# A change to a kernel

A Trainium2 kernel in Tile for eight cores. Each change is traced through the code before it is run; then its result is given, and at the end why.

## The inputs

From the reference program:

~~~python
kernel_name = 'mk_adj_ffn_d2_adj_r2_130863'
~~~

The reference program's inputs, by name, type and shape, before any split over the cores:

~~~text
x: bfloat16 [128, 128, 128]
adj: bfloat16 [128, 128, 128]
L0_gnn_W_w: bfloat16 [128, 128]
L0_gnn_W_b: bfloat16 [128]
L0_gnn_a_w: bfloat16 [256]
L0_gnn_a_b: bfloat16 [1]
L0_ffn_ln_w: bfloat16 [128]
L0_ffn_ln_b: bfloat16 [128]
L0_ffn_W: bfloat16 [128, 128]
L0_ffn_b: bfloat16 [128]
L1_gnn_weight: bfloat16 [256, 128]
L1_gnn_bias: bfloat16 [128]
L1_ffn_Wr: bfloat16 [128, 8]
L1_ffn_br: bfloat16 [8]
L1_ffn_ln_g: bfloat16 [8, 128]
L1_ffn_ln_b: bfloat16 [8, 128]
L1_ffn_W1: bfloat16 [8, 128, 512]
L1_ffn_b1: bfloat16 [8, 512]
L1_ffn_W2: bfloat16 [8, 512, 128]
L1_ffn_b2: bfloat16 [8, 128]
~~~

## The kernel

This version passes the check below. Lines that stand in the diff are not repeated here, as marked.

~~~python
from concourse import mybir
from concourse.masks import make_identity
F32 = mybir.dt.float32
F16 = mybir.dt.float16
BF = mybir.dt.bfloat16
A = mybir.AluOpType
F = mybir.ActivationFunctionType
ET = mybir.EngineType
X_AX = mybir.AxisListType.X
NG = 16
GPG = 4
NGRP = NG // GPG
T = GPG * 128
PC = 2 * GPG
N_IT = 30
EPS = 1e-5
PERIOD = 5820
SCHED = (
    {"mm": 763, "tanh": 1227, "acc": 1854, "silu": 2346, "s1": 3316, "sq": 2973, "msq": 3995, "s2": 3458, "v": 4198, "pow": 4400, "tr": 5563, "sn": 6035, "bias": 4407},
    {"mm": 2424, "tanh": 2887, "acc": 3600, "silu": 4064, "s1": 4691, "sq": 4691, "msq": 5239, "s2": 5155, "v": 5494, "pow": 5696, "tr": 6850, "sn": 7513, "bias": 5297},
    {"mm": 3050, "tanh": 3513, "acc": 4140, "silu": 4604, "s1": 5830, "sq": 5571, "msq": 6169, "s2": 6240, "v": 6579, "pow": 6781, "tr": 7940, "sn": 8404, "bias": 8510},
    {"mm": 4848, "tanh": 5346, "acc": 5973, "silu": 6437, "s1": 7116, "sq": 7064, "msq": 7529, "s2": 7528, "v": 7895, "pow": 8097, "tr": 9687, "sn": 10151, "bias": 7258},
)
def input_shard_spec():
    return {
        "x": (("core_a", "core_b", "hbm"), None, None),
        "adj": (("core_a", "core_b", "hbm"), None, None),
    }
def kernel(tc, ins, outs):
    nc = tc.nc
    out = outs[0]
    with (
        tc.sbuf_pool(name="const", bufs=1) as cp,
        tc.sbuf_pool(name="big", bufs=1) as bp,
        tc.sbuf_pool(name="work", bufs=6) as wp,
        tc.sbuf_pool(name="small", bufs=8) as sp,
        tc.psum_pool(name="pr", bufs=2) as pr,
    ):
        py_cm = tc.psum_pool(name="py", bufs=1)
        py = py_cm.__enter__()
# ... lines 41 to 46 stand in the diff
            t = cp.tile(shape, BF, name="l_" + name)
            eng.dma_start(out=t[:], in_=ap)
            return t
        for g in range(NGRP):
            gs = slice(g * GPG, (g + 1) * GPG)
            nc.sync.dma_start(out=xb[:, gs, :], in_=ins["x"][gs, :, :].rearrange("g n d -> n g d"))
            nc.sync.dma_start(out=ab[:, gs, :], in_=ins["adj"][gs, :, :].rearrange("g n d -> n g d"))
        q = nc.scalar
# ... lines 55 to 60 stand in the diff
        fb = load(q, "fb", [128, 1], ins["L0_ffn_b"][:].rearrange("(p o) -> p o", o=1))
        q = nc.sync
        lng = load(q, "lng", [128, 8], ins["L1_ffn_ln_g"][:, :].rearrange("e d -> d e"))
        lnb = load(q, "lnb", [128, 8], ins["L1_ffn_ln_b"][:, :].rearrange("e d -> d e"))
        w1 = load(q, "w1", [128, 8, 512], ins["L1_ffn_W1"][:, :, :].rearrange("e d h -> d e h"))
        b1r = load(q, "b1r", [1, 8 * 512], ins["L1_ffn_b1"][:, :].flatten().rearrange("(o p) -> o p", o=1))
        gw = load(q, "gw", [128, 2, 128], ins["L1_gnn_weight"][:, :].rearrange("(k d) f -> d k f", k=2))
        wr = load(q, "wr", [128, 8], ins["L1_ffn_Wr"][:, :])
        br_bc = load(q, "br", [128, 8], ins["L1_ffn_br"][:].partition_broadcast(128))
        w2 = load(q, "w2", [128, 8, 4, 128], ins["L1_ffn_W2"][:, :, :].rearrange("e (c h) d -> h e c d", c=4))
        gbrow = cp.tile([128, 128], BF, name="gbrow")
        nc.gpsimd.memset(gbrow[:], 0.0)
        q.dma_start(out=gbrow[0:1, :], in_=ins["L1_gnn_bias"][:].rearrange("(o p) -> o p", o=1))
        b2sel = cp.tile([PC * 8, PC, 128], BF, name="b2sel")
# ... lines 75 to 82 stand in the diff
        nc.vector.tensor_copy(idh[:], id32[:])
        id001 = cp.tile([128, 128], F16, name="id001")
        nc.vector.tensor_scalar(id001[:], id32[:], 0.01, None, A.mult)
        cmh = cp.tile([128, 128], F16, name="cmh")
        nc.vector.tensor_scalar(cmh[:], id32[:], -1.0 / 128, None, A.add)
        def const(name, shape, dt, val):
            t = cp.tile(shape, dt, name=name)
            nc.gpsimd.memset(t[:], val)
            return t
        meanh = const("meanh", [128, 1], F16, 1.0 / 128)
        meanb = const("meanb", [128, 1], BF, 1.0 / 128)
        mhalf = const("mhalf", [128, PC], F32, -0.5)
        onesh = const("onesh", [128, T], F16, 1.0)
        onesb = const("onesb", [1, 128], BF, 1.0 / 128)
        Y = [py.tile([128, T], F32, name="Y%d" % g) for g in range(NGRP)]
        def centre_free(src, name):
            m = cp.tile([128, 1], F32, name=name + "m")
            nc.vector.tensor_reduce(m[:], src, X_AX, A.add)
            nc.vector.tensor_scalar(m[:], m[:], -1.0 / 128, None, A.mult)
# ... lines 102 to 124 stand in the diff
            nc.vector.tensor_tensor(fbias[:], fbias[:], fb[:], A.add)
            p = pr.tile([128, T], F32, name="PR")
            nc.tensor.matmul(p[:, 0:128], wlc[:], id32[:], start=True, stop=True)
            nc.tensor.matmul(p[0:1, 128:256], fbias[:], id32[:], start=True, stop=True)
            nc.scalar.copy(ffn_w[:], p[:, 0:128])
            nc.scalar.copy(fbrow[0:1, :], p[0:1, 128:256])
        gnn_w = cp.tile([128, 256], F16, name="gnn_w")
        wrh = cp.tile([128, 8], F16, name="wrh")
        def prep_gnn():
            p = pr.tile([128, T], F32, name="PR")
            nc.tensor.matmul(p[:, 0:256], cmh[:], gw[:].rearrange("p k f -> p (k f)"), start=True, stop=True)
            nc.tensor.matmul(p[:, 256:264], cmh[:], wr[:], start=True, stop=True)
            nc.scalar.copy(gnn_w[:], p[:, 0:256])
            nc.scalar.copy(wrh[:], p[:, 256:264])
        w1h = cp.tile([128, 8, 512], F16, name="w1h")
        lsub = cp.tile([128, 8], F32, name="lsub")
        lngf = cp.tile([128, 8], F32, name="lngf")
        me = cp.tile([128, 8, 128], F16, name="me")
        def prep_me():
# ... lines 144 to 151 stand in the diff
            nc.tensor.matmul(p[:], onesb[:], b1r[:, e * 512:(e + 1) * 512], start=False, stop=True)
            evac(e, w1h[:, e, :], p[:])
        def evac(which, dst, src):
            if which % 2 == 0:
                nc.scalar.copy(dst, src)
            else:
                nc.vector.tensor_copy(dst, src)
        def pow_half(v, dtype, n=GPG):
            r = sp.tile([128, n], dtype, name="rs%d" % n + str(dtype))
            nc.gpsimd.tensor_tensor(r[:], v, mhalf[:, 0:n], A.pow)
            return r
        def chunk(ap, c):
            return ap[:, c * 128:(c + 1) * 128]
        def comb(ap, j):
            return ap.rearrange("p (i j) -> p j i", j=GPG)[:, j, :]
        def bcast(r16):
            rb = pr.tile([128, T], F16, name="PR")
            for c in range(GPG):
                nc.tensor.transpose(chunk(rb[:], c), r16[:, c:c + 1].to_broadcast([128, 128]), idh[:])
            return rb
        def scale(sT, rb):
            sn = wp.tile([128, T], F16, name="sn")
            nc.vector.tensor_tensor(sn[:], sT, rb[:], A.mult)
# ... lines 175 to 286 stand in the diff
        def f_mm(g, it):
            nc.tensor.matmul(Y[g][:, :], cmh[:] if it == 0 else ffn_w[:], sn_of[g][:], start=(it == 0), stop=True)
        def f_tanh(g, it):
            st = st_of[g] = {}
            st["t"] = wp.tile([128, T], F16, name="t")
            nc.scalar.activation(st["t"][:], Y[g][:, :], F.Tanh)
        def f_acc(g, it):
            nc.tensor.matmul(Y[g][:, :], id001[:], st_of[g]["t"][:], start=False, stop=True, skip_group_check=True)
        def f_silu(g, it):
            s = st_of[g]["s"] = wp.tile([128, T], F16, name="s")
            nc.scalar.activation(s[:], Y[g][:, :], F.Silu)
        def f_s1(g, it):
            s = st_of[g]["s"]
            q = st_of[g]["q1"] = pq.tile([128, 128], F32, name="Q1")
            for c in range(GPG):
                nc.tensor.matmul(q[:, c:c + 1], chunk(s, c), meanh[:], start=True, stop=True)
        def f_msq(g, it):
            m = st_of[g]["msq"] = sp.tile([128, GPG], F32, name="msq")
            nc.scalar.activation(m[:], st_of[g]["q1"][:, 0:GPG], F.Square)
        def f_sq(g, it):
            s = st_of[g]["s"]
            q = st_of[g]["sq"] = wp.tile([128, T], BF, name="sq")
            nc.vector.tensor_tensor(q[:], s[:], s[:], A.mult)
        def f_s2(g, it):
            sq = st_of[g]["sq"]
            q = st_of[g]["q2"] = pq.tile([128, 128], F32, name="Q2")
            for c in range(GPG):
                nc.tensor.matmul(q[:, c:c + 1], chunk(sq, c), meanb[:], start=True, stop=True)
        def f_v(g, it):
            st = st_of[g]
            v = st["v"] = sp.tile([128, GPG], F32, name="v")
            nc.vector.scalar_tensor_tensor(v[:], st["q2"][:, 0:GPG], EPS, st["msq"][:], op0=A.add, op1=A.subtract)
        def f_pow(g, it):
            st_of[g]["r"] = pow_half(st_of[g]["v"][:], F16)
        def f_tr(g, it):
            st_of[g]["rb"] = bcast(st_of[g]["r"])
        def f_sn(g, it):
# ... lines 324 to 468 stand in the diff
        ph = ph_cm.__enter__()
        hs_of = {}
        every = [bp.tile([128, 8, T], BF, name="every%d" % g) for g in range(NGRP)]
        outv = out[:, :, :].rearrange("a n d -> (a n d)").rearrange("(r g p f) -> g p r f", r=8, g=NGRP, p=128)
        def up(g, e):
            hs_of[(g, e)] = []
            for k in range(2):
                hp = ph.tile([128, 2, T], F32, name="hp")
                for j in range(2):
                    hc = 2 * k + j
                    nc.tensor.matmul(hp[:, j, :], w1h[:, e, hc * 128:(hc + 1) * 128], xc_of[g][:], start=True, stop=True)
                h = wp.tile([128, 2, T], F16, name="h")
                nc.scalar.activation(h[:], hp[:], F.Gelu)
                hs_of[(g, e)].append(h)
        def down(g, e):
            hs = hs_of.pop((g, e))
            if e == 0:
                residual(g)
            yp = pr.tile([128, GPG, 128], F32, name="PR")
            for j in range(GPG):
                for hc in range(4):
                    nc.tensor.matmul(yp[:, j, :], chunk(hs[hc // 2][:, hc % 2, :], j), w2[:, e, hc, :], start=(hc == 0), stop=(hc == 3))
            dst = X
            if e == 7:
                dst = bp.tile([128, GPG, 128], BF, name="mine%d" % g)
            for j in range(GPG):
                k = g * GPG + j
                nc.vector.scalar_tensor_tensor(dst[:, j if e == 7 else k, :], yp[:, j, :], gate_of[g // 2][:, (g % 2) * GPG + j, e:e + 1], X[:, k, :], op0=A.mult, op1=A.add)
            return dst
        def send(g, mine):
            with tc.collective(replica_groups=[list(range(8))], shared_outs=[every[g][:]], sems=1) as cc:
                (recv,) = cc.sems
                cc.remote_dma_broadcast_einops(every[g][:], mine[:].rearrange("p j d -> p (j d)"), remote_sem=recv, repeat="R p f -> S p R f")
                cc.wait_inc(recv, 16, acquire=[every[g][:]])
            nc.sync.dma_start(out=outv[g], in_=every[g][:])
# ... lines 504 to 511 stand in the diff
                dst = down(*u)
                if u[1] == 7:
                    send(u[0], dst)
        ph_cm.__exit__(None, None, None)
~~~

## The check

Each version is built for the chip and then run in the instruction-level simulator with its race detector on. The run must end, and the outputs must be finite and agree with the reference within bounds. A version can fail by a data race, a semaphore race, a deadlock, NaN or inf, wrong values, a read of memory that it has not written, or a refusal by the build. The simulator fills memory that was never written with NaN and refuses most reads of bytes that still belong to an earlier tile. Tile gives a tile its slot at its first write; tiles of one tag take their slots in the order in which the code first writes them, while other ready work may be reordered; a deadlock over slots is found when the kernel is built.

## Change 1, to the kernel above

~~~diff
--- before.py
+++ after.py
@@ -41,6 +41,8 @@
         pq_cm = tc.psum_pool(name="pq", bufs=1)
         pq = pq_cm.__enter__()
         everything = {ET.PE, ET.Activation, ET.DVE, ET.Pool}
+        id32 = cp.tile([128, 128], F32, name="id32")
+        make_identity(nc, id32[:])
         xb = bp.tile([128, NG, 128], BF, name="xb")
         ab = bp.tile([128, NG, 128], BF, name="ab")
         def load(eng, name, shape, ap):
@@ -55,6 +57,7 @@
         ww = load(q, "ww", [128, 128], ins["L0_gnn_W_w"][:, :])
         a2 = load(q, "a2", [128, 1], ins["L0_gnn_a_w"][128:256].rearrange("(p o) -> p o", o=1))
         wb = load(q, "wb", [128, 1], ins["L0_gnn_W_b"][:].rearrange("(p o) -> p o", o=1))
+        q = nc.sync
         fw = load(q, "fw", [128, 128], ins["L0_ffn_W"][:, :])
         flw = load(q, "flw", [128, 128], ins["L0_ffn_ln_w"][:].partition_broadcast(128))
         flb = load(q, "flb", [128, 128], ins["L0_ffn_ln_b"][:].partition_broadcast(128))
@@ -75,8 +78,6 @@
         nc.gpsimd.memset(b2sel[:], 0.0)
         for c in range(PC):
             q.dma_start(out=b2sel[8 * c:8 * c + 8, c, :], in_=ins["L1_ffn_b2"][:, :])
-        id32 = cp.tile([128, 128], F32, name="id32")
-        make_identity(nc, id32[:])
         idb = cp.tile([128, 128], BF, name="idb")
         nc.vector.tensor_copy(idb[:], id32[:])
         idh = cp.tile([128, 128], F16, name="idh")
@@ -102,23 +103,24 @@
             o = cp.tile([128, 128], F32, name=name)
             nc.vector.tensor_scalar(o[:], src, m[:, 0:1], None, A.add)
             return o
-        wc = centre_free(ww[:], "wc")
-        a2f = cp.tile([128, 1], F32, name="a2f")
-        nc.vector.tensor_copy(a2f[:], a2[:])
-        nc.tensor.matmul(Y[0][:, 0:128], wc[:], id32[:], start=True, stop=True)
-        nc.tensor.matmul(Y[0][:, 128:129], wc[:], a2f[:], start=True, stop=True)
         gat_w = cp.tile([128, 129], F16, name="gat_w")
-        nc.vector.tensor_copy(gat_w[:], Y[0][:, 0:129])
         wbf = cp.tile([128, 1], F32, name="wbf")
-        nc.vector.tensor_copy(wbf[:], wb[:])
+        def prep_gat():
+            wc = centre_free(ww[:], "wc")
+            a2f = cp.tile([128, 1], F32, name="a2f")
+            nc.vector.tensor_copy(a2f[:], a2[:])
+            nc.vector.tensor_copy(wbf[:], wb[:])
+            nc.tensor.matmul(Y[3][:, 0:128], wc[:], id32[:], start=True, stop=True)
+            nc.tensor.matmul(Y[3][:, 128:129], wc[:], a2f[:], start=True, stop=True)
+            nc.vector.tensor_copy(gat_w[:], Y[3][:, 0:129])
         ffn_w = cp.tile([128, 128], F16, name="ffn_w")
         fbrow = cp.tile([128, 128], F16, name="fbrow")
         nc.gpsimd.memset(fbrow[:], 0.0)
-        wl = cp.tile([128, 128], F32, name="wl")
-        nc.gpsimd.tensor_tensor(wl[:], fw[:], flw[:], A.mult)
-        wlb = cp.tile([128, 128], F32, name="wlb")
-        nc.gpsimd.tensor_tensor(wlb[:], fw[:], flb[:], A.mult)
         def prep_ffn():
+            wl = cp.tile([128, 128], F32, name="wl")
+            nc.gpsimd.tensor_tensor(wl[:], fw[:], flw[:], A.mult)
+            wlb = cp.tile([128, 128], F32, name="wlb")
+            nc.gpsimd.tensor_tensor(wlb[:], fw[:], flb[:], A.mult)
             wlc = centre_free(wl[:], "wlc")
             fbias = cp.tile([128, 1], F32, name="fbias")
             nc.vector.tensor_reduce(fbias[:], wlb[:], X_AX, A.add)
@@ -144,8 +146,8 @@
             nc.gpsimd.tensor_copy(lngf[:], lng[:])
             nc.gpsimd.tensor_tensor(lsub[:], lnb[:], lng[:], A.subtract)
             nc.gpsimd.tensor_scalar(lsub[:], lsub[:], 1.0 / 128, None, A.mult)
-            for e in range(8):
-                nc.gpsimd.tensor_scalar(me[:, e, :], id32[:], lngf[:, e:e + 1], lsub[:, e:e + 1], A.mult, A.add)
+        def prep_me1(e):
+            nc.gpsimd.tensor_scalar(me[:, e, :], id32[:], lngf[:, e:e + 1], lsub[:, e:e + 1], A.mult, A.add)
         def prep_expert(e):
             p = pr.tile([128, T], F32, name="PR")
             nc.tensor.matmul(p[:], me[:, e, :], w1[:, e, :], start=True, stop=False)
@@ -175,112 +177,115 @@
             return sn
         def per_chunk(ap, w):
             return ap.rearrange("p (c o) -> p c o", o=1).to_broadcast([128, ap.shape[1], w])
-        def pair_var(st, srcs, pick=chunk, extra=None, extra2=None):
-            def a():
-                st["sq"] = []
-                for sT in srcs():
-                    sq = wp.tile([128, T], BF, name="sq")
-                    nc.vector.tensor_tensor(sq[:], sT, sT, A.mult)
-                    st["sq"].append(sq)
-                q = st["q1"] = pq.tile([128, 128], F32, name="Q1")
-                for i, sT in enumerate(srcs()):
-                    for c in range(GPG):
-                        k = i * GPG + c
-                        nc.tensor.matmul(q[:, k:k + 1], pick(sT, c), meanh[:], start=True, stop=True)
-                        if extra is not None:
-                            extra(q, k, pick(sT, c))
-            def b():
-                m = st["msq"] = sp.tile([128, PC], F32, name="pmsq")
-                nc.scalar.activation(m[:], st["q1"][:, 0:PC], F.Square)
-                if extra2 is not None:
-                    extra2()
+        events = []
+        def at(t, fn, *args):
+            events.append((t, len(events), fn, args))
+        def seq(t, *items):
+            for dt, fn in items:
+                at(t, fn)
+                t += dt
+            return t
+        def var_steps(st, src, pick=chunk, logits=None):
+            def sq():
+                st["sq"] = wp.tile([128, T], BF, name="sq")
+                nc.vector.tensor_tensor(st["sq"][:], src, src, A.mult)
+            def s1():
+                q = pq.tile([128, 128], F32, name="Q1")
+                for c in range(GPG):
+                    nc.tensor.matmul(q[:, c:c + 1], pick(src, c), meanh[:], start=True, stop=True)
+                if logits is not None:
+                    logits[0](q)
+                m = st["msq"] = sp.tile([128, GPG], F32, name="msq")
+                nc.scalar.activation(m[:], q[:, 0:GPG], F.Square)
+                if logits is not None:
+                    logits[1](q)
+            def s2():
                 q = st["q2"] = pq.tile([128, 128], F32, name="Q2")
-                for i, sq in enumerate(st["sq"]):
-                    for c in range(GPG):
-                        k = i * GPG + c
-                        nc.tensor.matmul(q[:, k:k + 1], pick(sq[:], c), meanb[:], start=True, stop=True)
-            def c():
-                d = st["d"] = sp.tile([128, PC], F32, name="d0")
-                nc.vector.tensor_tensor(d[:], st["q2"][:, 0:PC], st["msq"][:], A.subtract)
-            return [a, b, c]
-        def clamp_pow(st, key, eps, dtype):
-            v = sp.tile([128, PC], F32, name="v" + key)
+                for c in range(GPG):
+                    nc.tensor.matmul(q[:, c:c + 1], pick(st["sq"][:], c), meanb[:], start=True, stop=True)
+            def d():
+                st["d"] = sp.tile([128, GPG], F32, name="d0")
+                nc.vector.tensor_tensor(st["d"][:], st["q2"][:, 0:GPG], st["msq"][:], A.subtract)
+            return [(20, sq), (440, s1), (310, s2), (200, d)]
+        def clamp(st, key, eps):
+            v = st["v" + key] = sp.tile([128, GPG], F32, name="v" + key)
             nc.vector.tensor_scalar(v[:], st["d"][:], 0.0, eps, A.max, A.add)
-            st[key] = pow_half(v[:], dtype, PC)
-        def weave(*tracks):
-            items = [(lag + i, n, f) for n, (lag, fs) in enumerate(tracks) for i, f in enumerate(fs)]
-            for _, _, f in sorted(items, key=lambda z: z[:2]):
-                f()
         XT = bp.tile([128, NG * 128], F16, name="XT")
         xT = bp.tile([128, NG * 128], F16, name="xT")
         adjT = bp.tile([128, NG, 128], BF, name="adjT")
         sn_of = {}
         def gsl(ap, g):
             return ap[:, g * T:(g + 1) * T]
-        def gat(p):
+        def norm_steps(g):
             st = {}
-            grp = (2 * p, 2 * p + 1)
+            def v():
+                clamp(st, "n", EPS)
+            def pw():
+                st["r"] = pow_half(st["vn"][:], F16)
+            def tr():
+                st["rb"] = bcast(st["r"])
+            def sn():
+                sn_of[g] = scale(gsl(XT, g), st["rb"])
+            return var_steps(st, gsl(XT, g)) + [(228, v), (1102, pw), (520, tr), (460, sn)]
+        def gat(g, t):
+            st = {}
+            Yc = Y[g][:, :].rearrange("p (c d) -> p c d", c=GPG)
             def tr_x():
-                for g in grp:
-                    ps = pr.tile([128, T], BF, name="PR")
-                    for c in range(GPG):
-                        nc.tensor.transpose(chunk(ps[:], c), xb[:, g * GPG + c, :], idb[:])
-                    nc.scalar.copy(gsl(xT, g), ps[:])
+                ps = pr.tile([128, T], BF, name="PR")
+                for c in range(GPG):
+                    nc.tensor.transpose(chunk(ps[:], c), xb[:, g * GPG + c, :], idb[:])
+                nc.scalar.copy(gsl(xT, g), ps[:])
             def tr_adj():
-                for g in grp:
-                    ps = pr.tile([128, T], BF, name="PR")
-                    for c in range(GPG):
-                        nc.tensor.transpose(chunk(ps[:], c), ab[:, g * GPG + c, :], idb[:])
-                    nc.vector.tensor_copy(adjT[:, g * GPG:(g + 1) * GPG, :].rearrange("p g i -> p (g i)"), ps[:])
-            def logit(q, k, xc):
-                nc.tensor.matmul(q[:, 16 + k:17 + k], xc, gat_w[:, 128:129], start=True, stop=True)
+                ps = pr.tile([128, T], BF, name="PR")
+                for c in range(GPG):
+                    nc.tensor.transpose(chunk(ps[:], c), ab[:, g * GPG + c, :], idb[:])
+                st["pa"] = ps
+            def ev_adj():
+                nc.vector.tensor_copy(adjT[:, g * GPG:(g + 1) * GPG, :].rearrange("p g i -> p (g i)"), st["pa"][:])
+            def v():
+                clamp(st, "g", EPS)
+            def pw():
+                st["r"] = pow_half(st["vg"][:], F32)
             def hmm():
-                clamp_pow(st, "r", EPS, F32)
-                for g in grp:
-                    for c in range(GPG):
-                        nc.tensor.matmul(chunk(Y[g], c), chunk(gsl(xT, g), c), gat_w[:, 0:128], start=True, stop=True)
+                for c in range(GPG):
+                    nc.tensor.matmul(chunk(Y[g], c), chunk(gsl(xT, g), c), gat_w[:, 0:128], start=True, stop=True)
+                q = st["ql"] = pq.tile([128, 128], F32, name="Q1")
+                for c in range(GPG):
+                    nc.tensor.matmul(q[:, c:c + 1], chunk(gsl(xT, g), c), gat_w[:, 128:129], start=True, stop=True)
+            def logit():
+                f = sp.tile([128, GPG], F32, name="f")
+                nc.vector.tensor_tensor(f[:], st["ql"][:, 0:GPG], st["r"][:], A.mult)
+                st["E"] = sp.tile([128, GPG], BF, name="Eb")
+                nc.scalar.activation(st["E"][:], f[:], F.Exp)
             def soft():
-                f = sp.tile([128, PC], F32, name="f")
-                nc.vector.tensor_tensor(f[:], st["q1"][:, 16:16 + PC], st["r"][:], A.mult)
-                st["E"] = sp.tile([128, PC], BF, name="Eb")
-                nc.scalar.activation(st["E"][:], f[:], F.Exp)
-                rE = sp.tile([128, PC], F32, name="rE")
+                rE = st["rE"] = sp.tile([128, GPG], F32, name="rE")
                 nc.vector.tensor_tensor(rE[:], st["E"][:], st["r"][:], A.mult)
-                st["hE"] = []
-                for i, g in enumerate(grp):
-                    hE = wp.tile([128, GPG, 128], BF, name="hE")
-                    nc.vector.tensor_tensor(hE[:], Y[g][:, :].rearrange("p (c d) -> p c d", c=GPG), per_chunk(rE[:, i * GPG:(i + 1) * GPG], 128), A.mult)
-                    st["hE"].append(hE)
+            def soft2():
+                hE = st["hE"] = wp.tile([128, GPG, 128], BF, name="hE")
+                nc.vector.tensor_tensor(hE[:], Yc, per_chunk(st["rE"][:], 128), A.mult)
+                q = st["q3"] = pq.tile([128, 128], F32, name="Q2")
+                for c in range(GPG):
+                    nc.tensor.matmul(q[:, c:c + 1], adjT[:, g * GPG + c, :], st["E"][:, c:c + 1], start=True, stop=True)
             def agg():
-                q = pq.tile([128, 128], F32, name="Q2")
-                for k in range(PC):
-                    nc.tensor.matmul(q[:, k:k + 1], adjT[:, p * PC + k, :], st["E"][:, k:k + 1], start=True, stop=True)
-                rd = sp.tile([128, PC], F32, name="rd")
-                nc.vector.reciprocal(rd[:], q[:, 0:PC])
-                st["o"] = []
-                for i, g in enumerate(grp):
-                    for c in range(GPG):
-                        nc.tensor.matmul(chunk(Y[g], c), adjT[:, g * GPG + c, :], st["hE"][i][:, c, :], start=True, stop=True)
-                    o = wp.tile([128, GPG, 128], F16, name="go")
-                    nc.vector.tensor_tensor(o[:], Y[g][:, :].rearrange("p (c d) -> p c d", c=GPG), per_chunk(rd[:, i * GPG:(i + 1) * GPG], 128), A.mult)
-                    st["o"].append(o)
+                st["rd"] = sp.tile([128, GPG], F32, name="rd")
+                nc.vector.reciprocal(st["rd"][:], st["q3"][:, 0:GPG])
+                for c in range(GPG):
+                    nc.tensor.matmul(chunk(Y[g], c), adjT[:, g * GPG + c, :], st["hE"][:, c, :], start=True, stop=True)
+            def agg2():
+                o = st["o"] = wp.tile([128, GPG, 128], F16, name="go")
+                nc.vector.tensor_tensor(o[:], Yc, per_chunk(st["rd"][:], 128), A.mult)
             def back():
-                for i, g in enumerate(grp):
-                    ps = pr.tile([128, T], F32, name="PR")
-                    for c in range(GPG):
-                        nc.tensor.matmul(chunk(ps[:], c), xb[:, g * GPG + c, :], idb[:], start=True, stop=False)
-                        nc.tensor.matmul(chunk(ps[:], c), st["o"][i][:, c, :], idh[:], start=False, stop=True)
-                    nc.scalar.activation(gsl(XT, g), ps[:], F.Identity, bias=wbf[:, 0:1])
-            return [tr_x, tr_adj] + pair_var(st, lambda: [gsl(xT, g) for g in grp], extra=logit) + [hmm, soft, agg, back]
-        def norm(p):
-            st = {}
-            grp = (2 * p, 2 * p + 1)
-            def pw():
-                clamp_pow(st, "rh", EPS, F16)
-            def ap():
-                for i, g in enumerate(grp):
-                    sn_of[g] = scale(gsl(XT, g), bcast(st["rh"][:, i * GPG:(i + 1) * GPG]))
-            return pair_var(st, lambda: [gsl(XT, g) for g in grp]) + [pw, ap]
+                ps = st["ps"] = pr.tile([128, T], F32, name="PR")
+                for c in range(GPG):
+                    nc.tensor.matmul(chunk(ps[:], c), xb[:, g * GPG + c, :], idb[:], start=True, stop=False)
+                    nc.tensor.matmul(chunk(ps[:], c), st["o"][:, c, :], idh[:], start=False, stop=True)
+            def back2():
+                nc.scalar.activation(gsl(XT, g), st["ps"][:], F.Identity, bias=wbf[:, 0:1])
+            t = seq(t, (1250, tr_x), *var_steps(st, gsl(xT, g)), (228, v))
+            seq(t - 500, (600, tr_adj), (1, ev_adj))
+            seq(t, (300, pw), (802, hmm))
+            t = seq(t + 1102, (470, logit), (200, soft), (727, soft2), (625, agg), (727, agg2), (1050, back), (716, back2))
+            return seq(t, *norm_steps(g))
         st_of = {}
         def f_bias(g, it):
             nc.tensor.matmul(Y[g][:, :], fbrow[:], onesh[:], start=True, stop=False)
@@ -324,145 +329,134 @@
             sn_of[g] = scale(st_of[g]["s"][:], st_of[g]["rb"])
         STAGE = {"bias": f_bias, "mm": f_mm, "tanh": f_tanh, "acc": f_acc, "silu": f_silu, "s1": f_s1, "msq": f_msq,
                  "sq": f_sq, "s2": f_s2, "v": f_v, "pow": f_pow, "tr": f_tr, "sn": f_sn}
-        def ffn_end(p):
-            grp = (2 * p, 2 * p + 1)
-            def mm():
-                for g in grp:
-                    nc.tensor.matmul(Y[g][:, :], fbrow[:], onesh[:], start=True, stop=False)
-                    nc.tensor.matmul(Y[g][:, :], idh[:], gsl(XT, g), start=False, stop=False)
-                    nc.tensor.matmul(Y[g][:, :], ffn_w[:], sn_of[g][:], start=False, stop=True)
-            def ev():
-                for g in grp:
-                    evac(g, gsl(XT, g), Y[g][:, :])
-            return [mm, ev]
-        def gnn(p):
-            st = {}
-            grp = (2 * p, 2 * p + 1)
-            def p2():
-                st["p2"] = []
-                for g in grp:
-                    for c in range(GPG):
-                        nc.tensor.matmul(chunk(Y[g], c), chunk(sn_of[g], c), gnn_w[:, 128:256], start=True, stop=True)
-                    t = wp.tile([128, T], BF, name="p2s")
-                    evac(g, t[:], Y[g][:, :])
-                    st["p2"].append(t)
-            def o1():
-                st["o"] = []
-                for g in grp:
-                    o = pr.tile([128, T], F32, name="PR")
-                    nc.tensor.matmul(o[:], gbrow[:], onesh[:], start=True, stop=False)
-                    nc.tensor.matmul(o[:], gnn_w[:, 0:128], sn_of[g][:], start=False, stop=False)
-                    st["o"].append(o)
-            def o2():
-                for i, g in enumerate(grp):
-                    for c in range(GPG):
-                        nc.tensor.matmul(chunk(st["o"][i], c), chunk(st["p2"][i], c), adjT[:, g * GPG + c, :], start=False, stop=(c == GPG - 1))
-            def res():
-                for i, g in enumerate(grp):
-                    o = st["o"][i]
-                    if i == 0:
-                        ro = wp.tile([128, T], F16, name="ro")
-                        nc.scalar.activation(ro[:], o[:], F.Relu)
-                        st["ro"] = ro
-                    else:
-                        nc.vector.scalar_tensor_tensor(gsl(XT, g), o[:], 0.0, gsl(XT, g), op0=A.max, op1=A.add)
-                nc.vector.tensor_tensor(gsl(XT, grp[0]), gsl(XT, grp[0]), st["ro"][:], A.add)
-            return [p2, o1, o2, res]
         xc_of = {}
         gate_of = {}
         gT_of = {}
         X = bp.tile([128, NG, 128], F32, name="X")
-        def route(p):
+        qs_of = [bp.tile([128, PC, 8], F32, name="qs%d" % p) for p in range(2)]
+        r1_of = [bp.tile([128, PC], F32, name="r1%d" % p) for p in range(2)]
+        def mid(g, t):
             st = {}
-            grp = (2 * p, 2 * p + 1)
+            half = slice((g % 2) * GPG, (g % 2 + 1) * GPG)
+            def pre():
+                nc.tensor.matmul(Y[g][:, :], fbrow[:], onesh[:], start=True, stop=False)
+                nc.tensor.matmul(Y[g][:, :], idh[:], gsl(XT, g), start=False, stop=False)
+            def mm():
+                nc.tensor.matmul(Y[g][:, :], ffn_w[:], sn_of[g][:], start=False, stop=True)
+            def ev():
+                evac(g, gsl(XT, g), Y[g][:, :])
+            def p2():
+                for c in range(GPG):
+                    nc.tensor.matmul(chunk(Y[g], c), chunk(sn_of[g], c), gnn_w[:, 128:256], start=True, stop=True)
+            def p2e():
+                st["p2"] = wp.tile([128, T], BF, name="p2s")
+                evac(g, st["p2"][:], Y[g][:, :])
+            def o():
+                o = st["o"] = pr.tile([128, T], F32, name="PR")
+                nc.tensor.matmul(o[:], gbrow[:], onesh[:], start=True, stop=False)
+                nc.tensor.matmul(o[:], gnn_w[:, 0:128], sn_of[g][:], start=False, stop=False)
+                for c in range(GPG):
+                    nc.tensor.matmul(chunk(o, c), chunk(st["p2"], c), adjT[:, g * GPG + c, :], start=False, stop=(c == GPG - 1))
+            def res():
+                nc.vector.scalar_tensor_tensor(gsl(XT, g), st["o"][:], 0.0, gsl(XT, g), op0=A.max, op1=A.add)
+            def log_mm(q):
+                for c in range(GPG):
+                    nc.tensor.matmul(q[:, 16 + 8 * c:24 + 8 * c], comb(gsl(XT, g), c), wrh[:], start=True, stop=True)
+            def log_ev(q):
+                nc.scalar.copy(qs_of[g // 2][:, half, :], q[:, 16:16 + GPG * 8].rearrange("p (c e) -> p c e", e=8))
+            def v():
+                clamp(st, "12", EPS * EPS / (1.0 + EPS))
+                clamp(st, "1", EPS)
+            def pw():
+                st["r12"] = pow_half(st["v12"][:], F16)
+            def pw1():
+                nc.gpsimd.tensor_tensor(r1_of[g // 2][:, half], st["v1"][:], mhalf[:, 0:GPG], A.pow)
+            def tr():
+                st["rb"] = bcast(st["r12"])
+            def sn():
+                st["sn"] = wp.tile([128, T], F16, name="sn")
+                nc.vector.tensor_tensor(st["sn"][:].rearrange("p (j i) -> p j i", j=GPG), gsl(XT, g).rearrange("p (i j) -> p j i", j=GPG),
+                                        st["rb"][:].rearrange("p (j i) -> p j i", j=GPG), A.mult)
+            def pc():
+                nc.tensor.matmul(Y[g][:, :], cmh[:], st["sn"][:], start=True, stop=True)
+            def xcs():
+                xc = xc_of[g] = bp.tile([128, T], F16, name="xc%d" % g)
+                if g % 2 == 0:
+                    nc.scalar.activation(xc[:], Y[g][:, :], F.Copy, bias=1.0, scale=(1.0 + EPS) ** -0.5)
+                else:
+                    nc.vector.tensor_scalar(xc[:], Y[g][:, :], (1.0 + EPS) ** -0.5, 1.0, A.mult, A.add)
+            at(t - 2000, pre)
+            t = seq(t, (460, mm), (720, ev), *norm_steps(g), (625, p2), (700, p2e), (1050, o), (727, res),
+                    *var_steps(st, gsl(XT, g), comb, (log_mm, log_ev)), (330, v), (1102, pw))
+            at(t + 400, pw1)
+            return seq(t, (520, tr), (727, sn), (500, pc), (700, xcs))
+        def gate(p, t):
+            st = {}
             bc = lambda ap: per_chunk(ap, 8)
-            def logit(q, k, xc):
-                nc.tensor.matmul(q[:, 16 + 8 * k:24 + 8 * k], xc, wrh[:], start=True, stop=True)
-            def pw():
-                clamp_pow(st, "r12", EPS * EPS / (1.0 + EPS), F16)
-                clamp_pow(st, "r1", EPS, F32)
-            def copy_q():
-                qs = st["qs"] = sp.tile([128, PC, 8], F32, name="qs")
-                nc.scalar.copy(qs[:], st["q1"][:, 16:16 + PC * 8].rearrange("p (c e) -> p c e", e=8))
-            def ap():
-                for i, g in enumerate(grp):
-                    rb = bcast(st["r12"][:, i * GPG:(i + 1) * GPG])
-                    sn = wp.tile([128, T], F16, name="sn")
-                    nc.vector.tensor_tensor(sn[:].rearrange("p (j i) -> p j i", j=GPG), gsl(XT, g).rearrange("p (i j) -> p j i", j=GPG),
-                                            rb[:].rearrange("p (j i) -> p j i", j=GPG), A.mult)
-                    nc.tensor.matmul(Y[g][:, :], cmh[:], sn[:], start=True, stop=True)
-            def xcs():
-                for i, g in enumerate(grp):
-                    xc = xc_of[g] = bp.tile([128, T], F16, name="xc%d" % g)
-                    if i == 0:
-                        nc.scalar.activation(xc[:], Y[g][:, :], F.Copy, bias=1.0, scale=(1.0 + EPS) ** -0.5)
-                    else:
-                        nc.vector.tensor_scalar(xc[:], Y[g][:, :], (1.0 + EPS) ** -0.5, 1.0, A.mult, A.add)
-            def gate():
-                l = sp.tile([128, PC, 8], F32, name="l")
-                nc.vector.tensor_tensor(l[:], st["qs"][:], bc(st["r1"][:]), A.mult)
-                nc.vector.tensor_tensor(l[:], l[:], br_bc[:].rearrange("p (o e) -> p o e", o=1).to_broadcast([128, PC, 8]), A.add)
-                m1 = sp.tile([128, PC], F32, name="m1")
-                nc.vector.tensor_reduce(m1[:], l[:], X_AX, A.max)
-                e1 = sp.tile([128, PC, 8], F32, name="e1")
-                nc.vector.tensor_tensor(e1[:], l[:], bc(m1[:]), A.is_ge)
-                l2 = sp.tile([128, PC, 8], F32, name="l2")
-                nc.vector.scalar_tensor_tensor(l2[:], e1[:], -1e30, l[:], op0=A.mult, op1=A.add)
-                m2 = sp.tile([128, PC], F32, name="m2")
-                nc.vector.tensor_reduce(m2[:], l2[:], X_AX, A.max)
-                e2 = sp.tile([128, PC, 8], F32, name="e2")
-                nc.vector.tensor_tensor(e2[:], l2[:], bc(m2[:]), A.is_ge)
-                dd = sp.tile([128, PC], F32, name="dd")
-                nc.vector.tensor_tensor(dd[:], m2[:], m1[:], A.subtract)
-                th = sp.tile([128, PC], F32, name="th")
-                nc.scalar.activation(th[:], dd[:], F.Tanh, scale=0.5)
-                st.update(e1=e1, e2=e2, th=th)
-            def gate2():
-                e1, e2, th = st["e1"], st["e2"], st["th"]
-                wa = sp.tile([128, PC], F32, name="wa")
-                nc.vector.tensor_scalar(wa[:], th[:], -0.5, 0.5, A.mult, A.add)
-                wb_ = sp.tile([128, PC], F32, name="wb")
-                nc.vector.tensor_scalar(wb_[:], th[:], 0.5, 0.5, A.mult, A.add)
-                nc.vector.tensor_tensor(e1[:], e1[:], bc(wa[:]), A.mult)
-                nc.vector.tensor_tensor(e2[:], e2[:], bc(wb_[:]), A.mult)
-                gt = gate_of[p] = bp.tile([128, PC, 8], F32, name="gate%d" % p)
-                nc.vector.tensor_tensor(gt[:], e1[:], e2[:], A.add)
-                gb = sp.tile([128, PC * 8], BF, name="gb")
-                nc.gpsimd.tensor_copy(gb[:], gt[:].rearrange("p c e -> p (c e)"))
-                st["gb"] = gb
-            def gate3():
+            new = lambda k, w=8: st.setdefault(k, sp.tile([128, PC, w] if w > 1 else [128, PC], F32, name="g_" + k))
+            tt = nc.vector.tensor_tensor
+            def tr():
                 pt = pr.tile([PC * 8, 128], BF, name="PR")
                 nc.tensor.transpose(pt[:], st["gb"][:], idb[:])
                 gT = gT_of[p] = bp.tile([PC * 8, 128], BF, name="gT%d" % p)
                 nc.vector.tensor_copy(gT[:], pt[:])
-            core = pair_var(st, lambda: [gsl(XT, g) for g in grp], comb, logit, copy_q) + [pw, ap, xcs]
-            return core, [gate, gate2, gate3]
+            def fin():
+                gt = gate_of[p] = bp.tile([128, PC, 8], F32, name="gate%d" % p)
+                tt(gt[:], st["e1"][:], st["e2"][:], A.add)
+                st["gb"] = sp.tile([128, PC * 8], BF, name="gb")
+                nc.gpsimd.tensor_copy(st["gb"][:], gt[:].rearrange("p c e -> p (c e)"))
+            brx = br_bc[:].rearrange("p (o e) -> p o e", o=1).to_broadcast([128, PC, 8])
+            return seq(
+                t,
+                (260, lambda: tt(new("l")[:], qs_of[p][:], bc(r1_of[p][:]), A.mult)),
+                (260, lambda: tt(st["l"][:], st["l"][:], brx, A.add)),
+                (260, lambda: nc.vector.tensor_reduce(new("m1", 1)[:], st["l"][:], X_AX, A.max)),
+                (260, lambda: tt(new("e1")[:], st["l"][:], bc(st["m1"][:]), A.is_ge)),
+                (260, lambda: nc.vector.scalar_tensor_tensor(new("l2")[:], st["e1"][:], -1e30, st["l"][:], op0=A.mult, op1=A.add)),
+                (260, lambda: nc.vector.tensor_reduce(new("m2", 1)[:], st["l2"][:], X_AX, A.max)),
+                (100, lambda: tt(new("dd", 1)[:], st["m2"][:], st["m1"][:], A.subtract)),
+                (150, lambda: tt(new("e2")[:], st["l2"][:], bc(st["m2"][:]), A.is_ge)),
+                (250, lambda: nc.scalar.activation(new("th", 1)[:], st["dd"][:], F.Tanh, scale=0.5)),
+                (80, lambda: nc.vector.tensor_scalar(new("wa", 1)[:], st["th"][:], -0.5, 0.5, A.mult, A.add)),
+                (120, lambda: nc.vector.tensor_scalar(new("wb", 1)[:], st["th"][:], 0.5, 0.5, A.mult, A.add)),
+                (130, lambda: tt(st["e1"][:], st["e1"][:], bc(st["wa"][:]), A.mult)),
+                (260, lambda: tt(st["e2"][:], st["e2"][:], bc(st["wb"][:]), A.mult)),
+                (700, fin),
+                (300, tr),
+            )
         def residual(g):
             pb = pr.tile([128, GPG, 128], F32, name="PR")
             for j in range(GPG):
                 nc.tensor.matmul(pb[:, j, :], comb(gsl(XT, g), j), idh[:], start=True, stop=False)
                 nc.tensor.matmul(pb[:, j, :], gT_of[g // 2][:], b2sel[:, (g % 2) * GPG + j, :], start=False, stop=True)
             nc.vector.tensor_copy(X[:, g * GPG:(g + 1) * GPG, :], pb[:])
-        tail = [prep_gnn] + [lambda e=e: prep_expert(e) for e in range(8)]
-        prep_me()
-        weave((0, gat(0) + norm(0)), (2, gat(1) + norm(1)), (4, [prep_ffn]), (10, tail))
-        events = []
+        def warm_table(func):
+            w = sp.tile([128, 1], F32, name="warm")
+            nc.scalar.activation(w[:], mhalf[:, 0:1], func)
+        at(3200, prep_gat)
+        ready = [gat(g, 4000 + 1460 * g) for g in range(NGRP)]
+        at(9000, prep_ffn)
+        at(ready[3] - 6000, warm_table, F.Silu)
+        base = max(r - SCHED[g]["mm"] for g, r in enumerate(ready))
         for it in range(N_IT):
             for g in range(NGRP):
                 for name, off in SCHED[g].items():
                     if name != "bias" or it < N_IT - 1:
-                        events.append((it * PERIOD + off, name, g, it))
+                        at(base + it * PERIOD + off, STAGE[name], g, it)
+        at(base + 2 * PERIOD, prep_me)
+        for e in range(8):
+            at(base + (e + 3) * PERIOD, prep_me1, e)
+        done = [base + (N_IT - 1) * PERIOD + SCHED[g]["sn"] + 460 for g in range(NGRP)]
+        at(done[0], prep_gnn)
+        at(base + (N_IT - 1) * PERIOD + max(s["silu"] for s in SCHED) + 600, warm_table, F.Gelu)
+        ready = [mid(g, done[g]) for g in range(NGRP)]
+        for e in range(8):
+            at(done[3] + 1500 + 1200 * e, prep_expert, e)
+        for p in range(2):
+            gate(p, ready[2 * p + 1] - 1000)
         with tc.manual_schedule(engines=everything):
-            for _, name, g, it in sorted(events):
-                STAGE[name](g, it)
-        gates = []
-        with tc.manual_schedule(engines=everything):
-            tracks = []
-            for p in range(2):
-                core, gt = route(p)
-                tracks.append((p, ffn_end(p) + norm(p) + gnn(p) + core))
-                gates += gt
-            weave(*tracks)
+            for _, _, fn, args in sorted(events, key=lambda z: z[:2]):
+                fn(*args)
         pq_cm.__exit__(None, None, None)
         py_cm.__exit__(None, None, None)
         ph_cm = tc.psum_pool(name="ph", bufs=3, reuse_waits="tile")
@@ -504,8 +498,6 @@
         units = [(g, e) for g in range(NGRP) for e in range(8)]
         with tc.manual_schedule(engines={ET.PE, ET.Activation, ET.DVE}):
             up(*units[0])
-            for f in gates:
-                f()
             for i, u in enumerate(units):
                 if i + 1 < len(units):
                     up(*units[i + 1])
~~~

### Trace

1. Hunks in order.
- `id32` and `make_identity` move up, before the loads.
- `q = nc.sync` is added before the `fw` load.
- The old `id32` lines go; `idb` and `idh` still read it later.
- GAT weight prep becomes `prep_gat`, using Y[3] in place of Y[0]; `wl` and `wlb` move into `prep_ffn`.
- `prep_me` loses its loop to `prep_me1(e)`.
- `pair_var`, `clamp_pow`, `weave` and the pairwise `gat`/`norm` become per-group steps. These touch PR (2 slots), Q1 and Q2 (1 slot each), Y[g], and the `wp` and `sp` tags.
- `ffn_end`, `gnn` and `route` become `mid` and `gate`, with new `qs_of` and `r1_of` tiles.
- All phases before the units enter one `events` list, sorted by time and issued in one `manual_schedule(engines=everything)`. The gate loop before the units goes.

2. Early hunks. Are the moved names written before they are read? `id32` is made before `idb`, `idh`, `id001` and `cmh`. `gat_w` and `wbf` are written at 3200; their first readers are `hmm` at 6748 and `back2` at 11349. `wl` is multiplied inside `prep_ffn` at 9000, before `centre_free(wl[:], "wlc")`. `fbrow` is memset up front, filled at 9000, and first read by `f_bias` after 15215. `prep_gat` uses Y[3] at 3200; group 3's `hmm` writes it at 11128. These close.

3. PSUM room. pr has 2 slots, py has four [128, 512] F32 tiles of one bank each, and pq has Q1 and Q2 at `bufs=1`. That is 2 + 4 + 2 = 8 banks, the whole PSUM by the Trainium skill's page on PSUM. Q1 and Q2 therefore have exactly one slot each.

4. Event times. `seq` places each item at t and then adds its dt. For `gat(g, t0)`, with t0 = 4000, 5460, 6920, 8380:
- `tr_x` t0, `sq` +1250, `s1` +1270, `s2` +1710, `d` +2020, `v` +2220, giving t = t0+2448.
- `tr_adj` +1948, `ev_adj` +2548, `pw` +2448, `hmm` +2748.
- `logit` +3550, `soft` +4020, `soft2` +4220, `agg` +4947, `agg2` +5572, `back` +6299, `back2` +7349.
- norm: `sq` +8065, `s1` +8085, `s2` +8525, `d` +8835, `v` +9035, `pw` +9263, `tr` +10365, `sn` +10885, end +11345.
So `ready` = 15345, 16805, 18265, 19725. Subtracting the `mm` offsets 763, 2424, 3050, 4848 gives 14582, 14381, 15215, 14877, hence base = 15215.

5. PR, two slots. Is a third tile ever first written while two are open? Open spans are `tr_adj` [5948,6548], [7408,8008], [8868,9468], [10328,10928]; `back` [10299,11349], [11759,12809], [13219,14269], [14679,15729]; norm `tr` [14365,14885], [15825,16345], [17285,17805], [18745,19265]. `prep_ffn` at 9000 opens and closes a tile within one function. At most two are open at any point. FFN `tr` begins at 20778. No trouble here.

6. Q1, one slot. `s1` writes Q1 and issues its `Square` read in one call, at 5270, 6730, 8190, 9650. `hmm` to `logit` holds it over [6748,7550], [8208,9010], [9668,10470], [11128,11930]. Norm `s1` is at 12085, 13545, 15005, 16465, and FFN starts at 18531. The spans are disjoint, by 18 at the tightest (6730 against 6748). Q1 closes.

7. Q2, one slot. It has two users in `gat`:
- `s2` writes `st["q2"]` and `d` reads it: `nc.vector.tensor_tensor(st["d"][:], st["q2"][:, 0:GPG], st["msq"][:], A.subtract)`. Spans: [5710,6020], [7170,7480], [8630,8940], [10090,10400].
- `soft2` writes `st["q3"]` under `name="Q2"` and `agg` reads it: `nc.vector.reciprocal(st["rd"][:], st["q3"][:, 0:GPG])`. Spans: [8220,8947], [9680,10407], [11140,11867], [12600,13327].
Group 0's [8220,8947] encloses group 2's [8630,8940]. Group 1's [9680,10407] encloses group 3's [10090,10400].

8. Is the overlap harmless, since reader and writer sit on different engines? A blocked PE write is harmless if the older tile's reader can still run on DVE. Follow the order:
- 8220: PE writes Q2 tile A (group 0, `q3`).
- 8630: PE's first write of Q2 tile B (group 2, `q2`) needs the only slot, so it waits until A's last reader has run.
- 8940: DVE gets `d` of group 2, which reads B and waits for PE's writes.
- 8947: DVE gets the `reciprocal` of group 0, the last reader of A.
The sort key is `z[:2]`, time then index, so 8940 comes before 8947. Both instructions are on `nc.vector`, and `everything` contains `ET.DVE`, so DVE keeps that order; the Trainium skill's page on TensorE calls the DVE queue strict FIFO. The cycle closes: B's write waits on the reciprocal, the reciprocal sits behind `d`, and `d` waits on B's write.

9. Could another line break the cycle? `q3` has no other reader, so A's release rests on that `reciprocal`. Its only other input comes from the PE matmuls at 8220, already issued, so data readiness is no obstacle; the DVE order is. In the removed code `agg` wrote its Q2 tile and took the `reciprocal` in the same function, so no second Q2 tile could fall between. Splitting it into `soft2` and `agg` opened the span. The matching norm spans (12525 to 12835 for group 0, against `q3` of group 3 from 12600) give a further overlap: norm `q2` is written at 12525, `q3` at 12600, norm `d` is at 12835 and the reciprocal at 13327. There DVE order matches slot order, so that pair would pass.

10. The remaining places. With `done` at base+168780 plus 6495, 7973, 8864, 10611, `mid`'s two Q2 spans of 310 each (at +1640 and +8022) stay apart across groups. `pre` for group 0 is issued at in-period offset 4495, after its last `silu` at 2346. `pw1` is at t+400 and `gate` at t+1447 of the odd group, so `r1_of` is written before it is read. `new` is called once per key. Nothing here is met before step 8.

11. Weighing. The Q2 cycle depends on no timing at run time: it follows from the sorted order, one slot and an in-order DVE. Slot deadlocks are found at the build, before any data moves. The forecast is a deadlock over the single Q2 slot, between group 2's variance and group 0's softmax denominator.

Verdict before the run: it deadlocks (chance of passing: 4 in 100).

### Result

The version deadlocked.

~~~text
concourse.bass_interp.DeadlockException: Deadlock detected!
Tile Q2_343 (needed by I-344, InstMatmult from kernel.py::205) is waiting for a slot of tag 'Q2' (without tag= or offset=, a tile's tag is its name) of pool 'pq' (bufs=1); all of that tag's slots are held by Q2_332.
If the tiles on a line above must be live at the same time, raise bufs= for their tag or give some of them another tag.
Core 0, ins I-345, InstMatmult from kernel.py::205 deadlocked waiting for instruction I-344, InstMatmult from kernel.py::205 to start in instruction I-345
Core 0, ins I-346, InstMatmult from kernel.py::205 deadlocked waiting for instruction I-344, InstMatmult from kernel.py::205 to start in instruction I-346
Core 0, ins I-349, InstMatmult from kernel.py::241 deadlocked waiting for instruction I-347, InstMatmult from kernel.py::205 to start in instruction I-349
Core 0, ins I-350, InstMatmult from kernel.py::241 deadlocked waiting for instruction I-349, InstMatmult from kernel.py::241 to start in instruction I-350
Core 0, ins I-351, InstMatmult from kernel.py::241 deadlocked waiting for instruction I-350, InstMatmult from kernel.py::241 to start in instruction I-351
Core 0, ins I-351, InstMatmult from kernel.py::241 deadlocked waiting for instruction I-349, InstMatmult from kernels/tile_own_1
~~~

## Trying a fix

Step 8 found this fault. Q2_332 is likely group 0's `q3` tile, opened at 8220, and Q2_343 group 2's `q2` tile at 8630. The group 2 subtraction precedes the group 0 `reciprocal` on DVE. The message is cut at its end.

~~~diff
--- before.py
+++ after.py
@@ -264,10 +264,10 @@
                 hE = st["hE"] = wp.tile([128, GPG, 128], BF, name="hE")
                 nc.vector.tensor_tensor(hE[:], Yc, per_chunk(st["rE"][:], 128), A.mult)
-                q = st["q3"] = pq.tile([128, 128], F32, name="Q2")
+            def agg():
+                q = pq.tile([128, 128], F32, name="Q2")
                 for c in range(GPG):
                     nc.tensor.matmul(q[:, c:c + 1], adjT[:, g * GPG + c, :], st["E"][:, c:c + 1], start=True, stop=True)
-            def agg():
                 st["rd"] = sp.tile([128, GPG], F32, name="rd")
-                nc.vector.reciprocal(st["rd"][:], st["q3"][:, 0:GPG])
+                nc.vector.reciprocal(st["rd"][:], q[:, 0:GPG])
                 for c in range(GPG):
                     nc.tensor.matmul(chunk(Y[g], c), adjT[:, g * GPG + c, :], st["hE"][:, c, :], start=True, stop=True)
~~~

`agg` now writes and reads its Q2 tile at one place in the order: 8947, 10407, 11867 and 13327. The variance spans end at 8940 and 10400, and group 0's norm holds [12525,12835], so none encloses these points. `prep_expert(2)` and `prep_expert(4)` in the tail meet two open PR tiles, but both evacuate on the scalar engine and DVE can free a slot. A fault hidden in left-out lines or SBUF room remains the risk; it weighs little. Chance of passing: 86 in 100.

The patched version passed the check.

The run confirms that `agg` can write and read its Q2 tile at one place and that the later phases then pass; the version was not run on a chip. The patch cures the fault. It gives up the early issue of the denominator matmuls, which stood at `soft2`, 727 earlier in the sorted order. The Q1 span from `hmm` to `logit` is split in the same way and clears `s1` by only 18.

## Why change 1 failed

The deciding rule: where a tag has one slot, last reads on an in-order engine have to come in the order of the first writes, because Tile releases a tile once all its accesses are done. The order comes from the sort and `manual_schedule`; the Trainium skill's TensorE page gives DVE as strict FIFO. Before the change, `agg` wrote its Q2 tile and took the reciprocal in one function.

On a chip. The build stops while the instructions are being ordered, so no program exists and nothing reaches a chip.

The trace in hindsight. Step 8 decided it, and its four times and single slot recount correctly. Step 7's spans hold too. Step 5's "At most two are open at any point" is false for the tail, which its list leaves out: `prep_expert(2)` and `prep_expert(4)` first write a third PR tile while two are open. That wait does no harm, because the readers that free a slot are on DVE and come before any DVE work that needs the blocked tile. Step 9's second overlap (12525, 12600, 12835, 13327) was rightly called harmless; in the patched version group 3 writes its denominator tile at 13327, past 12835, so that overlap is gone. The first result settles that the build stops at the Q2 slot and leaves `mid` and `gate` not run; the patched version ran them.

To carry over. When a change splits a one-slot tile's write and last read into separately timed events, list every span of that tag across groups and check that the last reads fall in the same order as the first writes on their in-order engine. A short span enclosed by a longer one is a cycle when both last reads are on one engine whose order the schedule keeps, as `manual_schedule` does here.
